# First version of a fused layer-norm block: 16-head causal attention with split-bf16 scores, plus an emulated fp8 dense branch, in hand-synchronised Bass

A Trainium2 kernel in raw Bass, reviewed for correctness before it was run.

## The reference

~~~python
import numpy as np
import jax
import jax.numpy as jnp
def _softmax(x, axis=-1):
    return jax.nn.softmax(x, axis=axis)
def _gelu(x):
    return jax.nn.gelu(x, approximate=True)
def _silu(x):
    return jax.nn.silu(x)
def _sigmoid(x):
    return jax.nn.sigmoid(x)
def _layernorm(x, axis=-1, eps=1e-05):
    m = jnp.mean(x, axis=axis, keepdims=True)
    v = jnp.var(x, axis=axis, keepdims=True)
    return (x - m) / jnp.sqrt(v + eps)
def _scatter_add(tgt, idx, src, axis=0):
    return tgt.at[idx].add(src)
def _segment_sum(src, seg, n):
    return jax.ops.segment_sum(src, seg, n)
kernel_name = 'mk_prb_d1_jaxref_r8_747e66'
def setup_inputs(seed: int=0):
    np.random.seed(seed)
    _w = jnp.asarray
    def _L0_attn_setup():
        import jax, jax.numpy as jnp
        import numpy as np
        D_MODEL = 128
        NUM_HEADS = 16
        D_K = D_MODEL // NUM_HEADS
        BATCH, SEQ = (2, 256)
        key = jax.random.key(seed)
        k = jax.random.split(key, 5)
        std = np.sqrt(2.0 / (D_MODEL + D_MODEL)).astype(np.float32)
        return {'x': jax.random.normal(k[0], (BATCH, SEQ, D_MODEL), dtype=jnp.float32), 'WQ': jax.random.normal(k[1], (D_MODEL, D_MODEL), dtype=jnp.float32) * std, 'WK': jax.random.normal(k[2], (D_MODEL, D_MODEL), dtype=jnp.float32) * std, 'WV': jax.random.normal(k[3], (D_MODEL, D_MODEL), dtype=jnp.float32) * std, 'WO': jax.random.normal(k[4], (D_MODEL, D_MODEL), dtype=jnp.float32) * std}
    _L0_attn_in = _L0_attn_setup()
    def _L0_ffn_setup():
        import jax, jax.numpy as jnp
        import numpy as np
        FEATURES = 128
        D_IN = 128
        def fp8_gemm_optimized(x, input_scale, kernel, kernel_scale):
            s_in = input_scale[0]
            s_k = kernel_scale[0]
            x_q = (x.astype(jnp.float32) / s_in).astype(jnp.float8_e4m3fn)
            k_q = (kernel.astype(jnp.float32) / s_k).astype(jnp.float8_e4m3fn)
            y = jnp.dot(x_q.astype(jnp.float32), k_q.astype(jnp.float32), preferred_element_type=jnp.float32)
            return y * (s_in * s_k)
        key = jax.random.key(seed)
        kx, kk, kb = jax.random.split(key, 3)
        x = jax.random.normal(kx, (4, 1024, D_IN), dtype=jnp.float32)
        limit = np.sqrt(6.0 / (D_IN + FEATURES)).astype(np.float32)
        kernel = jax.random.uniform(kk, (D_IN, FEATURES), dtype=jnp.float32, minval=-limit, maxval=limit).astype(jnp.bfloat16)
        input_scale = jnp.ones((1,), dtype=jnp.float32)
        kernel_scale = jnp.ones((1,), dtype=jnp.float32)
        bias = jnp.zeros((FEATURES,), dtype=jnp.bfloat16)
        return {'x': x, 'kernel': kernel, 'input_scale': input_scale, 'kernel_scale': kernel_scale, 'bias': bias}
    _L0_ffn_in = _L0_ffn_setup()
    _d = {'L0_attn_x': _L0_attn_in['x'], 'L0_attn_WQ': _L0_attn_in['WQ'], 'L0_attn_WK': _L0_attn_in['WK'], 'L0_attn_WV': _L0_attn_in['WV'], 'L0_attn_WO': _L0_attn_in['WO'], 'L0_ffn_kernel': _L0_ffn_in['kernel'], 'L0_ffn_input_scale': _L0_ffn_in['input_scale'], 'L0_ffn_kernel_scale': _L0_ffn_in['kernel_scale'], 'L0_ffn_bias': _L0_ffn_in['bias']}
    _x0 = _d['L0_attn_x']
    _d['L0_attn_x'] = jax.random.normal(jax.random.fold_in(jax.random.key(seed), 1), (2, 1024, 128), dtype=_x0.dtype)
    del _x0
    return _d
def reference(L0_attn_x, L0_attn_WQ, L0_attn_WK, L0_attn_WV, L0_attn_WO, L0_ffn_kernel, L0_ffn_input_scale, L0_ffn_kernel_scale, L0_ffn_bias):
    def _L0_attn_ref(x, WQ, WK, WV, WO):
        import jax, jax.numpy as jnp
        import numpy as np
        D_MODEL = 128
        NUM_HEADS = 16
        D_K = D_MODEL // NUM_HEADS
        BATCH, SEQ = (2, 256)
        B, S, E = x.shape
        mask = jnp.where(jnp.triu(jnp.ones((S, S), dtype=bool), k=1), -jnp.inf, 0.0).astype(x.dtype)
        def heads(W):
            return (x @ W).reshape(B, S, NUM_HEADS, D_K).transpose(0, 2, 1, 3)
        Q, K, V = (heads(WQ), heads(WK), heads(WV))
        score = jnp.einsum('bhqd,bhkd->bhqk', Q, K) / jnp.sqrt(jnp.asarray(D_K, x.dtype))
        score = score + mask
        score = score - jnp.max(score, axis=-1, keepdims=True)
        score = jnp.exp(score)
        score = score / jnp.sum(score, axis=-1, keepdims=True)
        out = jnp.einsum('bhqk,bhkd->bhqd', score, V)
        out = out.transpose(0, 2, 1, 3).reshape(B, S, E)
        return out @ WO
    def _L0_ffn_ref(x, kernel, input_scale, kernel_scale, bias):
        import jax, jax.numpy as jnp
        import numpy as np
        FEATURES = 128
        D_IN = 128
        def fp8_gemm_optimized(x, input_scale, kernel, kernel_scale):
            s_in = input_scale[0]
            s_k = kernel_scale[0]
            x_q = (x.astype(jnp.float32) / s_in).astype(jnp.float8_e4m3fn)
            k_q = (kernel.astype(jnp.float32) / s_k).astype(jnp.float8_e4m3fn)
            y = jnp.dot(x_q.astype(jnp.float32), k_q.astype(jnp.float32), preferred_element_type=jnp.float32)
            return y * (s_in * s_k)
        dtype = jnp.bfloat16
        x = x.astype(dtype)
        orig_shape = x.shape
        x2 = x.reshape(-1, x.shape[-1])
        y = fp8_gemm_optimized(x2, input_scale, kernel, kernel_scale)
        y = y.astype(dtype) + bias
        return y.reshape(orig_shape[:-1] + (FEATURES,))
    x = L0_attn_x
    xn = _layernorm(x, axis=-1)
    x = x + _L0_attn_ref(xn, L0_attn_WQ, L0_attn_WK, L0_attn_WV, L0_attn_WO) + _L0_ffn_ref(xn, L0_ffn_kernel, L0_ffn_input_scale, L0_ffn_kernel_scale, L0_ffn_bias)
    return x
_drawn_inputs = setup_inputs
def setup_inputs(seed=0):
    import zlib
    import numpy as np
    out = dict(_drawn_inputs(seed))
    spreads = {'L0_ffn_bias': (0.0, 0.1)}
    factors = {}
    for name, (base, spread) in spreads.items():
        noise = np.random.default_rng([zlib.crc32(name.encode()), seed]).standard_normal(out[name].shape)
        drawn = base * np.exp(spread * noise) if base else spread * noise
        out[name] = jnp.asarray(drawn.astype(out[name].dtype))
    for name, factor in factors.items():
        out[name] = (out[name] * factor).astype(out[name].dtype)
    return out
~~~

## The kernel

A first version; none has passed the check yet.

The kernel computes x + attention(LN(x)) + fp8-dense(LN(x)) on one core, taking heads four at a time in eight groups that alternate between two SBUF slots. Q and K are split into three bf16 parts, so a 72-row bf16 matmul reproduces fp32 scores. A first pass finds each query's maximum, which is fed back as three extra contraction rows so that Exp needs no bias. The maximum pass of group G+1 is interleaved on TensorE with the scores and values of group G, while GpSimd rounds the dense operands to e4m3fn values and the last group overlaps the dense and output projections.

~~~python
import concourse.bass as bass
from concourse import mybir
from contextlib import ExitStack
fp32 = mybir.dt.float32
bf16 = mybir.dt.bfloat16
fp8 = mybir.dt.float8e4
u32 = mybir.dt.uint32
ALU = mybir.AluOpType
ACT = mybir.ActivationFunctionType
AX = mybir.AxisListType
B, S, D = 2, 1024, 128
H = 16
DK = D // H
J = 4
GB = H // J
NG = B * GB
T = S // 128
C = 512
NC = S // C
TC = C // 128
NP = 3
SPLIT_ROWS = NP * NP * DK
PAD_ROWS = 96
MAX_ROWS = PAD_ROWS + NP
VW = 32
MASKED = -3.0e38
EPS = 1e-5
SCALE = float(DK) ** -0.5
BF16_ONES = 1.0019378662109375
FP8_TOP = 240.0
OVERFLOW = 7.3e35
P_RING = 6
S_RING = 2
A_RING = 3
def score_steps():
    steps = []
    for c in range(NC):
        first = TC * c
        for kb in range(first + 1):
            for pair in range(2):
                steps.append((c, [(C * n, 2 * pair + n, kb, 0, C, kb == first) for n in range(2)]))
        for pair in range(2):
            steps.append((c, [p for n in range(2) for p in (
                (C * n, 2 * pair + n, first + 1, 128, 384, True),
                (C * n + 384, 2 * pair + n, first + 3, 384, 128, True))]))
        steps.append((c, [(256 * j, j, first + 2, 256, 256, True) for j in range(J)]))
    return steps
def max_units():
    units = []
    for pair in (0, 2):
        for j in (pair, pair + 1):
            units.append((0, [(0, j, 3, 0, 4, True)], [(0, 1, 512, j, 3, None)]))
        for j in (pair, pair + 1):
            units.append((0, [(0, j, 2, 0, 3, True), (384, j, 0, 0, 1, True)],
                          [(0, 1, 384, j, 2, None), (384, 1, 128, j, 0, None)]))
        units.append((0, [(0, pair, 1, 0, 2, True), (256, pair + 1, 1, 0, 2, True)],
                      [(0, 2, 256, pair, 1, None)]))
    for pair in (0, 2):
        for j in (pair, pair + 1):
            for i in range(4, 8):
                units.append((1, [(0, j, i, 0, 4, False)], [(0, 1, 512, j, i, 0)]))
            units.append((1, [(0, j, 7, 4, 4, True)], [(0, 1, 512, j, 7, 1)]))
            units.append((1, [(0, j, 6, 4, 3, True), (384, j, 4, 4, 1, True)],
                          [(0, 1, 384, j, 6, 1), (384, 1, 128, j, 4, 1)]))
        units.append((1, [(0, pair, 5, 4, 2, True), (256, pair + 1, 5, 4, 2, True)],
                      [(0, 2, 256, pair, 5, 1)]))
    return units
STEPS = score_steps()
NSTEP = len(STEPS)
UNITS = max_units()
N0 = sum(c == 0 for c, _, _ in UNITS)
TURN = "turn"
RING = UNITS[:N0 + 4] + [(TURN, 0)] + [*UNITS[N0 + 4:], (TURN, 1)]
RING_ADD = -len(RING) % A_RING
NR = len(RING) + RING_ADD
Q0_FREE = sum(c == 0 for c, _ in STEPS)
K0_FREE = Q0_FREE + 2 * TC
VALUES = {}
_s = 0
while _s < NSTEP:
    _n = 1 if _s + 1 == NSTEP or STEPS[_s + 1][0] != STEPS[_s][0] else 2
    VALUES[_s + _n - 1 + 2] = list(range(_s, _s + _n))
    _s += _n
O0_DONE = Q0_FREE - 1 + 2
TURN1_PLACE = NSTEP - 1
FIRST_PLACE = 3
PLACES = {}
for _n in range(len(RING) - 1):
    PLACES.setdefault(FIRST_PLACE + _n * (TURN1_PLACE - FIRST_PLACE) // (len(RING) - 1), []).append(_n)
PLACES.setdefault(TURN1_PLACE, []).append(len(RING) - 1)
def attention_kernel(nc, x, wq, wk, wv, wo, wf, s_in, s_k, bias, out):
    ctx = ExitStack()
    with ctx:
        def sb(name, shape, dt):
            return ctx.enter_context(nc.sbuf_tensor(name, shape, dt))
        def sem(name):
            return ctx.enter_context(nc.semaphore(name))
        parts_dram = nc.dram_tensor("parts_dram", (2, NG, NP, 32, S), bf16, kind="Internal").ap()
        raw_dram = nc.dram_tensor("raw_dram", (NG, 128, S), fp32, kind="Internal").ap()
        xs = sb("xs", [128, B * T, D], fp32)
        xn = sb("xn", [128, B * T, D], fp32)
        stats = sb("stats", [128, B * T, 6], fp32)
        moments = sb("moments", [128, B * T, 2], fp32)
        std = sb("std", [128, B * T], fp32)
        rstd = sb("rstd", [128, B * T], fp32)
        eps = sb("eps", [128, 1], fp32)
        w_sb = sb("w_sb", [128, 4, D], fp32)
        w_qk = sb("w_qk", [128, 2, D], fp32)
        wf_sb = sb("wf_sb", [128, D], bf16)
        bias_sb = sb("bias_sb", [128, D], bf16)
        scales = sb("scales", [128, 2], fp32)
        inverse = sb("inverse", [128, 2], fp32)
        half_inverse = sb("half_inverse", [128, 2], fp32)
        scale_both = sb("scale_both", [128, 1], fp32)
        identf = sb("identf", [128, 128], fp32)
        identb = sb("identb", [128, 128], bf16)
        mask_qk = sb("mask_qk", [128, 128], bf16)
        mask_kq = sb("mask_kq", [128, 128], bf16)
        xnT = sb("xnT", [128, B * S], fp32)
        xnTb = sb("xnTb", [128, B * S], bf16)
        parts = sb("parts", [128, 2, NP, B * S], bf16)
        rest = sb("rest", [128, 2, C], fp32)
        qk1 = sb("qk1", [128, 2, S], fp32)
        v_all = sb("v_all", [128, NG, T, 32], fp32)
        xq = sb("xq", [128, B * S], bf16)
        kq = sb("kq", [128, D], bf16)
        f_a = sb("f_a", [128, C], fp32)
        f_b = sb("f_b", [128, C], fp32)
        f_c = sb("f_c", [128, C], fp32)
        f8_big = sb("f8_big", [128, C], fp8)
        f8_small = sb("f8_small", [128, C], fp8)
        qr = sb("qr", [128, 2, NC, J, C], bf16)
        kr = sb("kr", [128, 2, NC, J, C], bf16)
        vr = sb("vr", [128, 2, T, J, VW], fp32)
        probs = sb("probs", [128, P_RING, 2 * C], fp32)
        part_max = sb("part_max", [128, J * TC, 2], fp32)
        neg_max = sb("neg_max", [128, NC, J * TC], fp32)
        max_rest = sb("max_rest", [J * TC, 128], fp32)
        max_parts = sb("max_parts", [J * TC, NC, NP, 128], bf16)
        raw_sb = sb("raw_sb", [128, NC, C], fp32)
        att = sb("att", [128, NC * B, C], fp32)
        sums = sb("sums", [128, NC * B, C], fp32)
        y_sb = sb("y_sb", [128, 2, TC, D], bf16)
        ffn = sb("ffn", [128, B * T, D], bf16)
        y_out = sb("y_out", [128, NC * B, TC, D], fp32)
        ps = ctx.enter_context(nc.psum_tensor("ps", [128, 8, C], fp32))
        ps_scores = ps[:, 0:4, :].rearrange("p (s b) c -> p s (b c)", s=S_RING)
        ps_max = ps[:, 4:7, :]
        ps_out = ps[:, 7, :]
        x_loaded = [sem(f"x_loaded{b}") for b in range(B)]
        w_loaded = sem("w_loaded")
        f_loaded = sem("f_loaded")
        w_turned = sem("w_turned")
        consts_zero = sem("consts_zero")
        consts = sem("consts")
        rows_set = sem("rows_set")
        norm = sem("norm")
        std_ready = sem("std_ready")
        eps_set = sem("eps_set")
        xn_ready = sem("xn_ready")
        turned = sem("turned")
        xnT_ready = sem("xnT_ready")
        q_ready = sem("q_ready")
        k_ready = sem("k_ready")
        v_ready = sem("v_ready")
        hi_ready = sem("hi_ready")
        v_copied = sem("v_copied")
        qk1_ready = sem("qk1_ready")
        prep_chain = sem("prep_chain")
        parts_ready = sem("parts_ready")
        parts1_chain = sem("parts1_chain")
        g0_stored = [sem(f"g0_stored{c}") for c in range(NC)]
        stored = sem("stored")
        stored1 = sem("stored1")
        rows_loaded = [[sem(f"rows_loaded{s}{c}") for c in range(NC)] for s in range(2)]
        v_slot_ready = sem("v_slot_ready")
        scores_ready = sem("scores_ready")
        probs_ready = sem("probs_ready")
        probs_free = sem("probs_free")
        out_ready = sem("out_ready")
        out_free = sem("out_free")
        raw_stored = [sem(f"raw_stored{c}") for c in range(NC)]
        bank_ready = sem("bank_ready")
        bank_free = sem("bank_free")
        max_ready = sem("max_ready")
        max_chain = sem("max_chain")
        max_split = sem("max_split")
        max_rows = [sem(f"max_rows{c}") for c in range(NC)]
        quantised = sem("quantised")
        ffn_chain = sem("ffn_chain")
        ffn_ready = sem("ffn_ready")
        ffn_scaled = sem("ffn_scaled")
        ffn_done = sem("ffn_done")
        att_loaded = [sem(f"att_loaded{n}") for n in range(NC * B)]
        att_ready = sem("att_ready")
        fin_chain = sem("fin_chain")
        y_ready = sem("y_ready")
        y_used = sem("y_used")
        y_out_ready = sem("y_out_ready")
        out_stored = sem("out_stored")
        block = ctx.enter_context(nc.Block())
        x_tiles = x.rearrange("b (t p) d -> b p t d", p=128)
        out_tiles = out.rearrange("b (t p) d -> b p t d", p=128)
        NLOOP = (NG - 2) // 2
        @block.sync
        def _(sp):
            for b in range(B):
                sp.dma_start(xs[:, b * T:(b + 1) * T, :], x_tiles[b]).then_inc(x_loaded[b], 16)
                if b == 0:
                    for n, w in enumerate((wq, wk, wv)):
                        sp.dma_start(w_sb[:, n, :], w).then_inc(w_loaded, 16)
            def load_rows(G, s, c, what):
                if "q" in what:
                    for r in range(NP):
                        sp.dma_start(qr[24 * r:24 * r + 24, s, c, :, :],
                                     parts_dram[0, G].rearrange("p (d j) t -> (p d) j t", j=J)[:, :, c * C:(c + 1) * C]
                                     ).then_inc(rows_loaded[s][c], 16)
                if "k" in what:
                    for r in range(NP):
                        for p in range(NP):
                            o = 24 * r + DK * p
                            sp.dma_start(kr[o:o + DK, s, c, :, :],
                                         parts_dram[1, G, r].rearrange("(d j) t -> d j t", j=J)[:, :, c * C:(c + 1) * C]
                                         ).then_inc(rows_loaded[s][c], 16)
            for c in range(NC):
                sp.wait_ge(parts_ready, c + 1)
                for t in range(2):
                    sp.dma_start(parts_dram[t, 0, :, :, c * C:(c + 1) * C].rearrange("p r t -> r p t"),
                                 parts[0:32, t, :, c * C:(c + 1) * C]).then_inc(g0_stored[c], 16)
            for c in range(NC):
                sp.wait_ge(g0_stored[c], 32)
                if c == 0:
                    sp.wait_ge(rows_set, 2)
                load_rows(0, 0, c, "qk")
            sp.wait_ge(stored, 16 * 2 * NC * (GB - 1))
            for c in range(NC):
                load_rows(1, 1, c, "qk")
            def store_raw(G, c, done):
                sp.wait_ge(out_free, done + 1)
                sp.dma_start(raw_dram[G, :, c * C:(c + 1) * C], raw_sb[:, c, :]).then_inc(raw_stored[c], 16)
            def store_max_rows(G, s, c):
                sp.wait_ge(max_split, NC * G + c + 1)
                for p in range(NP):
                    sp.dma_start(qr[PAD_ROWS + p:PAD_ROWS + p + 1, s, c, :, :].rearrange("a j t -> a (j t)"),
                                 max_parts[:, c, p, :]).then_inc(max_rows[c], 16)
            def group(G, s, loads, maxima):
                if maxima:
                    pass
                if loads:
                    sp.wait_ge(scores_ready, NSTEP * G + Q0_FREE)
                    load_rows(G + 2, s, 0, "q")
                store_raw(G, 0, NC * G + 1)
                if maxima:
                    store_max_rows(G + 1, 1 - s, 0)
                if loads:
                    sp.wait_ge(scores_ready, NSTEP * G + K0_FREE)
                    load_rows(G + 2, s, 0, "k")
                    sp.wait_ge(scores_ready, NSTEP * (G + 1))
                    load_rows(G + 2, s, 1, "qk")
                if maxima:
                    store_max_rows(G + 1, 1 - s, 1)
            def group_end(G):
                store_raw(G, 1, NC * G + 2)
            for c in range(NC):
                store_max_rows(0, 0, c)
            sp.wait_ge(stored1, 16 * 2 * GB)
            with sp.Fori(0, NLOOP) as it:
                for s in range(2):
                    group(2 * it + s, s, True, True)
                    group_end(2 * it + s)
            group(NG - 2, 0, False, True)
            group_end(NG - 2)
            def load_att(b, c):
                src = raw_dram[b * GB:(b + 1) * GB, :, c * C:(c + 1) * C].rearrange("g (j r) t -> (g j) r t", j=J)
                n = b * NC + c
                sp.dma_start(att[:, n, :], src[:, 0:DK, :]).then_inc(att_loaded[n], 16)
                sp.dma_start(sums[:, n, :], src[:, DK:2 * DK, :]).then_inc(att_loaded[n], 16)
            for c in range(NC):
                sp.wait_ge(raw_stored[c], 16 * (GB + 1))
                load_att(0, c)
            group(NG - 1, 1, False, False)
            sp.wait_ge(raw_stored[0], 16 * (NG + 1))
            load_att(1, 0)
            def store_out(n):
                sp.wait_ge(y_out_ready, n + 1)
                b, c = divmod(n, NC)
                sp.dma_start(out_tiles[b, :, c * TC:(c + 1) * TC, :], y_out[:, n, :, :]).then_inc(out_stored, 16)
            store_out(0)
            store_out(1)
            group_end(NG - 1)
            sp.wait_ge(raw_stored[1], 16 * (NG + 1))
            load_att(1, 1)
            store_out(2)
            store_out(3)
            sp.wait_ge(out_stored, 16 * NC * B)
        @block.gpsimd
        def _(pool):
            pool.memset(identf[:], 0.0).then_inc(consts_zero, 1)
            pool.memset(identb[:], 0.0).then_inc(consts_zero, 1)
            pool.memset(mask_qk[:], 0.0).then_inc(consts_zero, 1)
            pool.memset(mask_kq[:], 0.0).then_inc(consts_zero, 1)
            pool.wait_ge(consts_zero, 4)
            for m in (identf, identb):
                pool.affine_select(out=m[:], in_=m[:], compare_op=ALU.not_equal, fill=1.0, base=0,
                                   pattern=[[-1, 128]], channel_multiplier=1).then_inc(consts, 1)
            pool.affine_select(out=mask_qk[:], in_=mask_qk[:], compare_op=ALU.is_ge, fill=MASKED, base=0,
                               pattern=[[-1, 128]], channel_multiplier=1).then_inc(consts, 1)
            pool.affine_select(out=mask_kq[:], in_=mask_kq[:], compare_op=ALU.is_ge, fill=MASKED, base=0,
                               pattern=[[1, 128]], channel_multiplier=-1).then_inc(consts, 1)
            pool.wait_ge(consts, 4)
            pool.memset(qr[64:PAD_ROWS].rearrange("p s c j t -> p (s c j t)").bitcast(u32), 0).then_inc(rows_set, 1)
            pool.wait_ge(rows_set, 2)
            pool.memset(vr[:], 1.0).then_inc(rows_set, 1)
            for n, w in enumerate((s_in, s_k)):
                pool.dma_start(scales[:, n:n + 1], w.rearrange("(a n) -> a n", a=1).broadcast_to([128, 1])).then_inc(f_loaded, 16)
            pool.dma_start(bias_sb[:], bias.rearrange("(a n) -> a n", a=1).broadcast_to([128, D])).then_inc(f_loaded, 16)
            pool.dma_start(wf_sb[:], wf).then_inc(f_loaded, 16)
            pool.dma_start(w_sb[:, 3, :], wo).then_inc(f_loaded, 16)
            for c in range(NC):
                pool.wait_ge(parts_ready, c + 1)
                for t in range(2):
                    for g in range(1, GB):
                        pool.dma_start(parts_dram[t, g, :, :, c * C:(c + 1) * C].rearrange("p r t -> r p t"),
                                       parts[32 * g:32 * g + 32, t, :, c * C:(c + 1) * C]).then_inc(stored, 16)
            def copy_v(G, s):
                pool.tensor_copy(vr[:, s, :, :, 0:DK],
                                 v_all[:, G, :, :].rearrange("p t (j d) -> p t j d", j=J)).then_inc(v_slot_ready, 1)
            pool.wait_ge(v_copied, 2)
            pool.wait_ge(rows_set, 3)
            copy_v(0, 0)
            copy_v(1, 1)
            done = 0
            for t in range(2):
                pool.wait_ge(qk1_ready, 2 * (NC - 1) + t + 1)
                src = qk1[:, t, :]
                to = [parts[:, t, p, S:2 * S] for p in range(NP)]
                for step in range(4):
                    if step == 0:
                        ins = pool.tensor_copy(to[0], src)
                    elif step == 1:
                        ins = pool.tensor_tensor(src, src, to[0], ALU.subtract)
                    elif step == 2:
                        ins = pool.tensor_copy(to[1], src)
                    else:
                        ins = pool.tensor_tensor(to[2], src, to[1], ALU.subtract)
                    done += 1
                    ins.then_inc(parts1_chain, 1)
                    pool.wait_ge(parts1_chain, done)
                for g in range(GB):
                    pool.dma_start(parts_dram[t, GB + g].rearrange("p r t -> r p t"),
                                   parts[32 * g:32 * g + 32, t, :, S:2 * S]).then_inc(stored1, 16)
            pool.wait_ge(f_loaded, 16 * 5)
            pool.wait_ge(norm, 3)
            pool.wait_ge(xnT_ready, B * NC)
            pool.tensor_copy(xnTb[:], xnT[:]).then_inc(ffn_chain, 1)
            pool.wait_ge(ffn_chain, 1)
            done = 1
            work = [(wf_sb[:, :], kq[:, :], 1)] + [
                (xnTb[:, n * C:(n + 1) * C], xq[:, n * C:(n + 1) * C], 0) for n in range(B * NC)]
            count = 0
            for src, dst, n in work:
                w = src.shape[1]
                a, bb, cc, big, small = f_a[:, 0:w], f_b[:, 0:w], f_c[:, 0:w], f8_big[:, 0:w], f8_small[:, 0:w]
                for ins in (
                    lambda: pool.tensor_scalar(a, src, half_inverse[:, n:n + 1], FP8_TOP, ALU.mult, ALU.min),
                    lambda: pool.tensor_scalar(a, a, -FP8_TOP, None, ALU.max),
                    lambda: pool.tensor_copy(big, a, saturate=False),
                    lambda: pool.tensor_copy(cc, big),
                    lambda: pool.tensor_scalar(bb, cc, -0.5, 0.5, ALU.max, ALU.min),
                    lambda: pool.tensor_tensor(cc, cc, bb, ALU.subtract),
                    lambda: pool.tensor_scalar(cc, cc, 2.0, None, ALU.mult),
                    lambda: pool.tensor_scalar(a, src, inverse[:, n:n + 1], 1.0, ALU.mult, ALU.min),
                    lambda: pool.tensor_scalar(a, a, -1.0, None, ALU.max),
                    lambda: pool.tensor_copy(small, a, saturate=False),
                    lambda: pool.tensor_tensor(cc, cc, small, ALU.add),
                    lambda: pool.tensor_scalar(a, cc, OVERFLOW, None, ALU.mult),
                    lambda: pool.tensor_tensor(bb, a, a, ALU.subtract),
                ):
                    ins().then_inc(ffn_chain, 1)
                    done += 1
                    pool.wait_ge(ffn_chain, done)
                pool.tensor_tensor(dst, cc, bb, ALU.add).then_inc(quantised, 1)
                count += 1
                pool.wait_ge(quantised, count)
            def next_v(G, s):
                pool.wait_ge(probs_free, NSTEP * (G + 1) + P_RING)
                copy_v(G + 2, s)
            with pool.Fori(0, NLOOP) as it:
                for s in range(2):
                    next_v(2 * it + s, s)
            for n in range(B * NC):
                pool.wait_ge(ffn_scaled, n + 1)
                pool.tensor_tensor(ffn[:, n * TC:(n + 1) * TC, :], y_sb[:, n % 2, :, :],
                                   bias_sb[:, :].unsqueeze(1).broadcast_to([128, TC, D]), ALU.add).then_inc(ffn_done, 1)
        @block.scalar
        def _(act):
            act.wait_ge(w_loaded, 48)
            for n in range(2):
                act.activation(w_qk[:, n, :].rearrange("p (g d j) -> p g d j", g=GB, j=J),
                               w_sb[:, n, :].rearrange("p (g j d) -> p g d j", g=GB, j=J), ACT.Copy).then_inc(w_turned, 1)
            for b in range(B):
                act.wait_ge(norm, b + 1)
                act.wait_ge(eps_set, 1)
                act.activation(std[:, b * T:(b + 1) * T], moments[:, b * T:(b + 1) * T, 1], ACT.Sqrt,
                               bias=eps[:, 0:1]).then_inc(std_ready, 1)
                for c in range(NC):
                    n = b * NC + c
                    act.wait_ge(turned, n + 1)
                    act.activation(xnT[:, n * C:(n + 1) * C], ps[:, n, :], ACT.Copy).then_inc(xnT_ready, 1)
                for c in range(NC):
                    n = b * NC + c
                    bq, bk, bv = PREP_BANKS[n]
                    if b == 0:
                        act.wait_ge(q_ready, n + 1)
                        act.activation(parts[:, 0, 0, n * C:(n + 1) * C], ps[:, bq, :], ACT.Copy).then_inc(hi_ready, 1)
                        act.wait_ge(k_ready, n + 1)
                        act.activation(parts[:, 1, 0, n * C:(n + 1) * C], ps[:, bk, :], ACT.Copy).then_inc(hi_ready, 1)
                    else:
                        act.wait_ge(q_ready, n + 1)
                        act.activation(qk1[:, 0, c * C:(c + 1) * C], ps[:, bq, :], ACT.Copy).then_inc(qk1_ready, 1)
                        act.wait_ge(k_ready, n + 1)
                        act.activation(qk1[:, 1, c * C:(c + 1) * C], ps[:, bk, :], ACT.Copy).then_inc(qk1_ready, 1)
                    act.wait_ge(v_ready, n + 1)
                    act.activation(
                        v_all[:, b * GB:(b + 1) * GB, c * TC:(c + 1) * TC, :],
                        ps[:, bv, :].rearrange("p (t g e) -> p g t e", t=TC, g=GB), ACT.Copy).then_inc(v_copied, 1)
            def exp_step(G, n, step):
                act.wait_ge(scores_ready, n + 1)
                act.wait_ge(probs_free, n + 1)
                act.activation(probs[:, step % P_RING, :], ps_scores[:, step % S_RING, :], ACT.Exp,
                               scale=SCALE).then_inc(probs_ready, 1)
            def copy_out(G, c):
                act.wait_ge(out_ready, NC * G + c + 1)
                act.wait_ge(raw_stored[c], 16 * (G + 1))
                act.activation(raw_sb[:, c, :], ps_out, ACT.Copy).then_inc(out_free, 1)
            def group(G, last=False):
                for step in range(2, NSTEP):
                    exp_step(G, NSTEP * G + step, step)
                    if step == O0_DONE:
                        copy_out(G, 0)
                if not last:
                    for step in range(2):
                        exp_step(G, NSTEP * (G + 1) + step, step)
                    copy_out(G, 1)
            act.sem_inc(probs_free, P_RING)
            act.sem_inc(out_free, 1)
            act.sem_inc(raw_stored[0], 16)
            act.sem_inc(raw_stored[1], 16)
            for step in range(2):
                exp_step(0, step, step)
            with act.Fori(0, NLOOP) as it:
                for s in range(2):
                    group(2 * it + s)
            group(NG - 2)
            for step in range(2, 7):
                exp_step(NG - 1, NSTEP * (NG - 1) + step, step)
            copy_out(NG - 1, 0)
            for step in range(7, NSTEP):
                exp_step(NG - 1, NSTEP * (NG - 1) + step, step)
                n = step - 7
                if n < B * NC:
                    act.wait_ge(ffn_ready, n + 1)
                    if n >= 2:
                        act.wait_ge(ffn_done, n - 1)
                    act.activation(y_sb[:, n % 2, :, :], ps_max[:, 0, :].rearrange("p (t d) -> p t d", d=D),
                                   ACT.Copy, scale=scale_both[:, 0:1]).then_inc(ffn_scaled, 1)
            copy_out(NG - 1, 1)
        @block.vector
        def _(dve):
            dve.memset(eps[:], EPS).then_inc(eps_set, 1)
            dve.memset(kr[64:128].rearrange("p s c j t -> p (s c j t)").bitcast(fp32), BF16_ONES).then_inc(rows_set, 1)
            chain = 0
            def link(ins):
                nonlocal chain
                chain += 1
                ins.then_inc(prep_chain, 1)
                dve.wait_ge(prep_chain, chain)
            def layer_norm(b):
                dve.wait_ge(x_loaded[b], 16)
                tiles = range(b * T, (b + 1) * T)
                for n in tiles:
                    last = dve.bn_stats(stats[:, n, :], xs[:, n, :])
                link(last)
                for n in tiles:
                    last = dve.bn_aggr(moments[:, n, :], stats[:, n, :])
                last.then_inc(norm, 1)
                dve.wait_ge(std_ready, b + 1)
                link(dve.reciprocal(rstd[:, b * T:(b + 1) * T], std[:, b * T:(b + 1) * T]))
                for n in tiles:
                    dve.tensor_scalar(xn[:, n, :], xs[:, n, :], moments[:, n, 0:1], rstd[:, n:n + 1],
                                      ALU.subtract, ALU.mult).then_inc(xn_ready, 1)
            def split(c):
                for t in range(2):
                    bank = PREP_BANKS[c][t]
                    cols = slice(c * C, (c + 1) * C)
                    dve.wait_ge(hi_ready, 2 * c + t + 1)
                    link(dve.tensor_tensor(rest[:, t, :], ps[:, bank, :], parts[:, t, 0, cols], ALU.subtract))
                    link(dve.tensor_copy(parts[:, t, 1, cols], rest[:, t, :]))
                    last = dve.tensor_tensor(parts[:, t, 2, cols], rest[:, t, :], parts[:, t, 1, cols], ALU.subtract)
                    if t == 0:
                        link(last)
                    else:
                        last.then_inc(parts_ready, 1)
            layer_norm(0)
            for c in range(NC):
                split(c)
            layer_norm(1)
            dve.wait_ge(f_loaded, 16 * 5)
            link(dve.reciprocal(inverse[:], scales[:]))
            link(dve.tensor_scalar(half_inverse[:], inverse[:], 0.5, None, ALU.mult))
            dve.tensor_tensor(scale_both[:], scales[:, 0:1], scales[:, 1:2], ALU.mult).then_inc(norm, 1)
            CHAIN = 2 * 4 + 1
            def maxima(G):
                links = 0
                def linked(ins):
                    nonlocal links
                    links += 1
                    ins.then_inc(max_chain, 1)
                    dve.wait_ge(max_chain, CHAIN * G + links)
                for n, unit in enumerate(RING):
                    dve.wait_ge(bank_ready, NR * G + n + 1)
                    bank = ps_max[:, n % A_RING, :]
                    if unit[0] == TURN:
                        c = unit[1]
                        rows = bank[0:J * TC, 0:128]
                        if not (isinstance(G, int) and G == 0):
                            dve.wait_ge(max_rows[c], 16 * NP * G)
                        to = [max_parts[:, c, p, :] for p in range(NP)]
                        linked(dve.tensor_copy(to[0], rows))
                        ins = dve.tensor_tensor(max_rest[:], rows, to[0], ALU.subtract)
                        linked(ins)
                        dve.sem_inc(bank_free, 1 + (RING_ADD if n == len(RING) - 1 else 0))
                        linked(dve.tensor_copy(to[1], max_rest[:]))
                        linked(dve.tensor_tensor(to[2], max_rest[:], to[1], ALU.subtract))
                        dve.sem_inc(max_split, 1)
                        continue
                    c, _, reductions = unit
                    for col, segs, length, j, i, part in reductions:
                        src = bank[:, col:col + segs * length].rearrange("p (a b) -> p a b", a=segs)
                        at = J * 0 + j * TC + i % TC
                        end = at + TC * (segs - 1) + 1
                        if part is None:
                            last = dve.tensor_reduce(neg_max[:, 0, at:end:TC], src, AX.X, ALU.max, negate=True)
                        else:
                            last = dve.tensor_reduce(part_max[:, at:end:TC, part], src, AX.X, ALU.max)
                    last.then_inc(bank_free, 1)
                    if n == N0 - 1:
                        dve.wait_ge(bank_free, NR * G + n + 1 + A_RING)
                        dve.sem_inc(max_ready, 1)
                    if n == len(RING) - 2:
                        dve.wait_ge(bank_free, NR * G + n + 1 + A_RING)
                        linked(dve.tensor_reduce(neg_max[:, 1, :], part_max[:], AX.X, ALU.max, negate=True))
                        dve.sem_inc(max_ready, 1)
            dve.sem_inc(bank_free, A_RING)
            maxima(0)
            with dve.Fori(0, NLOOP) as it:
                for s in range(2):
                    maxima(2 * it + s + 1)
            maxima(NG - 1)
            fin = 0
            def fin_link(ins):
                nonlocal fin
                fin += 1
                ins.then_inc(fin_chain, 1)
                dve.wait_ge(fin_chain, fin)
            def finish_att(n):
                dve.wait_ge(att_loaded[n], 32)
                fin_link(dve.reciprocal(sums[:, n, :], sums[:, n, :]))
                dve.tensor_tensor(att[:, n, :], att[:, n, :], sums[:, n, :], ALU.mult).then_inc(att_ready, 1)
            def finish_out(n):
                dve.wait_ge(y_ready, n + 1)
                tiles = slice(n * TC, (n + 1) * TC)
                ins = dve.tensor_tensor(y_out[:, n, :, :], ps_max[:, 1 + n % 2, :].rearrange("p (t d) -> p t d", d=D),
                                        xs[:, tiles, :], ALU.add)
                ins.then_inc(y_used, 1)
                dve.wait_ge(y_used, n + 1)
                dve.wait_ge(ffn_done, n + 1)
                dve.tensor_tensor(y_out[:, n, :, :], y_out[:, n, :, :], ffn[:, tiles, :], ALU.add).then_inc(y_out_ready, 1)
            finish_att(0)
            finish_att(1)
            finish_out(0)
            finish_out(1)
            finish_att(2)
            finish_out(2)
            finish_att(3)
            finish_out(3)
        @block.tensor
        def _(pe):
            pe.wait_ge(consts, 4)
            pe.wait_ge(w_loaded, 48)
            pe.wait_ge(w_turned, 2)
            for b in range(B):
                for c in range(NC):
                    n = b * NC + c
                    for i in range(TC):
                        pe.wait_ge(xn_ready, n * TC + i + 1)
                        last = pe.transpose(ps[:, n, i * 128:(i + 1) * 128], xn[:, n * TC + i, :], identf[:])
                    last.then_inc(turned, 1)
                for c in range(NC):
                    n = b * NC + c
                    bq, bk, bv = PREP_BANKS[n]
                    pe.wait_ge(xnT_ready, n + 1)
                    if n >= 2:
                        if n == 2:
                            pe.wait_ge(parts_ready, 1)
                            pe.wait_ge(v_copied, 1)
                        if n == 3:
                            pe.wait_ge(parts_ready, 2)
                            pe.wait_ge(v_copied, 2)
                    moving = xnT[:, n * C:(n + 1) * C]
                    pe.matmul(ps[:, bq, :], w_qk[:, 0, :], moving, start=True, stop=True).then_inc(q_ready, 1)
                    pe.matmul(ps[:, bk, :], w_qk[:, 1, :], moving, start=True, stop=True).then_inc(k_ready, 1)
                    for i in range(TC):
                        last = pe.matmul(ps[:, bv, i * 128:(i + 1) * 128], xnT[:, (n * TC + i) * 128:(n * TC + i + 1) * 128],
                                         w_sb[:, 2, :], start=True, stop=True)
                    last.then_inc(v_ready, 1)
            def ring_unit(G, s, n):
                unit = RING[n]
                bank = ps_max[:, n % A_RING, :]
                if unit[0] == TURN:
                    c = unit[1]
                    pe.wait_ge(max_ready, NC * G + c + 1)
                    pe.wait_ge(bank_free, NR * G + n + 1)
                    pe.transpose(bank[0:J * TC, 0:128], neg_max[:, c, :], identf[:]).then_inc(
                        bank_ready, 1 + (RING_ADD if n == len(RING) - 1 else 0))
                    return
                c, pieces, _ = unit
                if n == 0 or n == N0:
                    half = G // 2 if isinstance(G, int) else None
                pe.wait_ge(bank_free, NR * G + n + 1)
                for col, j, i, k0, nk, diag in pieces:
                    width = nk * 128
                    q0 = (i % TC) * 128
                    last = pe.matmul(bank[:, col:col + width], qr[0:PAD_ROWS, s, i // TC, j, q0:q0 + 128],
                                     kr[0:PAD_ROWS, s, k0 // TC, j, (k0 % TC) * 128:(k0 % TC) * 128 + width],
                                     start=True, stop=not diag)
                    if diag:
                        last = pe.matmul(bank[:, col + width - 128:col + width], identb[:], mask_qk[:],
                                         start=False, stop=True)
                last.then_inc(bank_ready, 1)
            def pass_a(G, s, turn, ns):
                for n in ns:
                    if n == 0:
                        pe.wait_ge(rows_loaded[s][0], 16 * 12 * (turn + 1))
                    if n == N0:
                        pe.wait_ge(rows_loaded[s][1], 16 * 12 * (turn + 1))
                    ring_unit(G, s, n)
            def scores(G, s, n, step):
                c, pieces = STEPS[step]
                if step == 0 or step == Q0_FREE:
                    pe.wait_ge(max_rows[c], 16 * NP * (G + 1))
                if not (isinstance(n, int) and n < S_RING):
                    pe.wait_ge(probs_ready, n + 1 - S_RING)
                for col, j, kb, q0, width, diag in pieces:
                    to = ps_scores[:, step % S_RING, :]
                    last = pe.matmul(to[:, col:col + width],
                                     kr[0:MAX_ROWS, s, kb // TC, j, (kb % TC) * 128:(kb % TC) * 128 + 128],
                                     qr[0:MAX_ROWS, s, c, j, q0:q0 + width], start=True, stop=not diag)
                    if diag:
                        last = pe.matmul(to[:, col:col + 128], identb[:], mask_kq[:], start=False, stop=True)
                last.then_inc(scores_ready, 1)
            def values(G, s, place):
                steps = VALUES.get(place)
                if steps is None:
                    return
                c = STEPS[steps[0]][0]
                first, final = steps[0] in (0, Q0_FREE), steps[-1] in (Q0_FREE - 1, NSTEP - 1)
                if steps[0] == 0:
                    pe.wait_ge(v_slot_ready, G + 1)
                if first:
                    pe.wait_ge(out_free, NC * G + c + 1)
                pe.wait_ge(probs_ready, NSTEP * G + steps[-1] + 1)
                todo = sorted(((k, step, p) for step in steps for k, p in enumerate(
                    sorted(STEPS[step][1], key=lambda p: (p[2], p[1])))), key=lambda e: (e[2][2], e[2][1]))
                for m, (_, step, (col, j, kb, q0, width, _)) in enumerate(todo):
                    ins = pe.matmul(ps_out[32 * j:32 * j + 32, q0:q0 + width], vr[:, s, kb, j, :],
                                    probs[:, step % P_RING, col:col + width], start=(kb == 0), stop=(kb == TC * c + 2),
                                    skip_group_check=True)
                if final:
                    ins.then_inc(out_ready, 1)
                    pe.wait_ge(out_ready, NC * G + c + 1)
                    pe.sem_inc(probs_free, len(steps))
                else:
                    ins.then_inc(probs_free, len(steps))
            def group(G, s, turn, following=True, extra=None):
                for place in range(2, NSTEP + 2):
                    if place < NSTEP:
                        scores(G, s, NSTEP * G + place, place)
                    elif following:
                        scores(G + 1, 1 - s, NSTEP * (G + 1) + place - NSTEP, place - NSTEP)
                    if following:
                        pass_a(G + 1, 1 - s, turn, PLACES.get(place, []))
                    values(G, s, place)
                    if extra:
                        extra(place)
            pe.wait_ge(v_copied, B * NC)
            pass_a(0, 0, 0, range(len(RING)))
            for step in range(2):
                scores(0, 0, step, step)
            with pe.Fori(0, NLOOP) as it:
                for s in range(2):
                    group(2 * it + s, s, it + s)
            group(NG - 2, 0, NG // 2 - 1)
            def dense(n):
                if n == 0:
                    pe.wait_ge(bank_free, NR * NG + A_RING)
                    pe.wait_ge(quantised, 1 + B * NC)
                else:
                    pe.wait_ge(ffn_scaled, n)
                for i in range(TC):
                    t = n * TC + i
                    last = pe.matmul(ps_max[:, 0, i * 128:(i + 1) * 128], xq[:, t * 128:(t + 1) * 128], kq[:],
                                     start=True, stop=True)
                last.then_inc(ffn_ready, 1)
            def project(n):
                pe.wait_ge(att_ready, n + 1)
                if n >= 2:
                    pe.wait_ge(y_used, n - 1)
                if n == 0:
                    pe.wait_ge(f_loaded, 16 * 5)
                for i in range(TC):
                    last = pe.matmul(ps_max[:, 1 + n % 2, i * 128:(i + 1) * 128], att[:, n, i * 128:(i + 1) * 128],
                                     w_sb[:, 3, :], start=True, stop=True)
                last.then_inc(y_ready, 1)
            def last_group_extra(place):
                if 7 <= place < 7 + B * NC:
                    dense(place - 7)
                if place == 11:
                    project(0)
                if place == 13:
                    project(1)
            group(NG - 1, 1, 0, following=False, extra=last_group_extra)
            project(2)
            project(3)
PREP_BANKS = [(4, 5, 6), (7, 0, 1), (4, 5, 6), (7, 0, 1)]
_INS = ['L0_attn_x', 'L0_attn_WQ', 'L0_attn_WK', 'L0_attn_WV', 'L0_attn_WO', 'L0_ffn_kernel',
        'L0_ffn_input_scale', 'L0_ffn_kernel_scale', 'L0_ffn_bias']
def kernel(**inputs):
    import numpy as _np
    import concourse.bacc as _bacc
    from concourse import mybir as _mybir
    from concourse.bass_utils import run_bass_kernel_spmd as _run
    nc = _bacc.Bacc("TRN2", target_bir_lowering=False, num_devices=1)
    arrays, args = {}, []
    for name in _INS:
        a = _np.ascontiguousarray(inputs[name])
        arrays[f"in_{name}"] = a
        args.append(nc.dram_tensor(f"in_{name}", a.shape, _mybir.dt.from_np(a.dtype), kind="ExternalInput").ap())
    out = nc.dram_tensor("out", (B, S, D), fp32, kind="ExternalOutput").ap()
    attention_kernel(nc, *args, out)
    r = _run(nc, [arrays], core_ids=[0])
    return r.results[0]["out"]
~~~

## The check

The check is the build for the chip, then a run in the instruction-level simulator with its race detector on. The run must end, and the outputs must be finite and agree with the reference within bounds. The ways it can end:

A. it passes
B. a data race: two accesses to the same memory (SBUF, PSUM or DRAM) that nothing orders, a PSUM bank conflict among them
C. a semaphore race: a wait that different increments can meet, or an increment or clear that is not ordered with a wait and can change what the wait sees
D. deadlock or hang: instructions wait on each other for ever, whether the build finds the cycle, the simulator stops, or the run times out
E. NaN or inf turns up in an output or on the way
F. wrong values: finite, but they differ from the reference by more than the check allows
G. a read of memory that was never written or still holds another tile's data, or an access out of bounds
H. the build refuses the kernel: no space, an operand or instruction that the hardware rules do not allow, or a check of the builder such as low-precision accumulation
I. the chip stops the program with an error

## The review, before the run

**Static counts.** `score_steps` gives 5 + 13, so NSTEP = 18, Q0_FREE = 5 and K0_FREE = 13. Steps 5..12 are the last readers of `kr` chunk 0, which matches K0_FREE. `max_units` gives 10 + 26, so RING = 38, RING_ADD = 1 and NR = 39.

**Maximum ring, banks 4..6.** PE waits `bank_free >= NR*G+n+1`. With the initial 3, that means unit n-3 is done.
- Across groups, n=0 of the next group needs 40 = 3+37, so unit 36, the last user of ring bank 0, is finished. n=1 needs 41, and TURN 1's double increment gives 42.
- `dense(0)` waits for 39*8+3 = 315, exactly the final total.
- `CHAIN = 9` equals 4+4+1 linked instructions.
- `neg_max` is rewritten only after `bank_ready` has shown the transpose done. `max_parts` is rewritten only after `max_rows[c] >= 48*G`.

**Scores, probs, values.** PE waits `probs_ready >= n-1` for two score slots, and ACT waits `probs_free >= n+1` with 6 preset. 18 is a multiple of both 2 and 6, so slots line up across groups. At place 14 the needed exp(12) wants 7 steps freed, and places 3..12 have freed 11. Every step fills all 1024 columns before Exp reads them.

**Bank 7.** The first values of each chunk wait for `out_free`. Starts fall on kb=0 over all 512 columns. The Trainium skill's PSUM page says a start clears bits per bank and quadrant, so the four heads in four quadrants do not disturb each other. The diagonal mask matmul directly follows its own start, before the next piece starts in that bank.

**Row slots.** The q load waits for 18G+5, k chunk 0 for 18G+13, and chunk 1 for 18(G+1). Each slot and chunk gets 3+9 = 12 DMAs, matching `16*12*(turn+1)`. Turns run `it` for slot 1, `it+1` for slot 0, and 3 for group 7.
- Maximum rows 96..98 of the other slot are written after all scores of G-1. For G=6, without the load waits, `out_free >= 14` and `max_split` give that order.
- Maximum-pass reads stop at row 96, so they are disjoint from those DMAs.

**Semaphore ambiguity.** Shared DMA semaphores are awaited at full totals: `stored` 192, `stored1` 128, `f_loaded` 80, `max_rows` 48 per group. Successive `raw_stored[c]` DMAs are serialised by ACT's wait in `copy_out`. `rows_set` value 2 can only be the qr and kr memsets, because Pool waits for 2 before the third increment.

**Prep banks.** n=1 reuses banks 0 and 1 after `xnT_ready >= 2`. n=2 and n=3 wait on `parts_ready` and `v_copied`. PE waits `v_copied >= 4` before the main work; this also covers Pool's later `copy_v` of batch 1 transitively.

**Deadlock.** Scores of G+1 at place 18 need the chunk-0 maximum rows, turned at place 8. SP reaches that store after `copy_out(G,0)`, which needs only place 6. In the tail, dense 0..3 and ACT steps 7..10 alternate without a cycle. `store_out(0)` and `store_out(1)` need projections at places 11 and 13, before `group_end(7)`.

**Uninitialised reads and space.** qr rows 72..95 are zero, and kr rows 72..98 are packed bf16 ones (0x3F803F80). vr columns 8..31 stay 1.0 for the sums. SBUF totals about 193 KB per partition, below the limit on the SBUF page of the Trainium skill.

**Numerics.** Nine part products recover fp32 scores. Masked scores stay near -3e38, which is finite, and Exp gives 0. The fp8 emulation uses 2·fp8(v/2) above 1 and fp8(v) below. 7.3e35 overflows only beyond 448, far from layer-norm values.

**Least trust.** The DMAs whose two sides differ in shape: `max_parts[:, c, p, :]` as [16,128] into [1,2048], and `src[:, 0:DK, :]` as [16,8,512] into [128,512]. Element order is right on both, but no line shows that the builder accepts them. `saturate=False` and increments above 1 on compute instructions share that doubt. The interleaved DRAM column halves also rely on exact overlap tests.

A 62%, B 7%, C 6%, D 5%, E 2%, F 5%, G 2%, H 10%, I 1%

Forecast: A

## The result

The version passed the check.

## Why

The check passed. Why it passed has to be read from the code, since no earlier try and no run with a part left out is shown. All the slips below are counted on paper and were not run.

**Maximum ring.** RING has 38 entries over three banks, so without padding a new group would not meet the banks in step. `RING_ADD = -len(RING) % A_RING` adds 1, and NR is 39.
- Unit 0 of the next group waits for 39(G+1)+1, which is 3 preset + 39G + 37. So unit 36, the last user of the same bank, is done.
- Had the increments and waits used 38, unit 1 of the next group would wait for entries 0..36 alone. PE could then write ring bank 1 while VectorE still reads TURN 1 there. Unit 36 would still be safe, because PE's TURN 1 waits for `max_ready`, which VectorE raises after that unit's reduction.
- In the turn, `dve.sem_inc(bank_free, ...)` comes after the linked subtract, the last reader of the bank.

**probs ring.** In the final values of a chunk, `pe.wait_ge(out_ready, NC * G + c + 1)` stands before `pe.sem_inc(probs_free, len(steps))`. Otherwise `ins.then_inc(probs_free, len(steps))` sits on the matmul itself. A slot is thus freed only after its read completes. A bare `sem_inc` without the wait could free it early.

**Row slots.** `load_rows(G + 2, s, 0, "q")` follows `scores_ready` 18G+5. The chunk-0 keys follow 18G+13, because steps 5..12 still read them. Releasing both at 18G+5 would let a DMA overwrite `kr` under steps 5..12. PE waits `16 * 12 * (turn + 1)`, the full three q and nine k DMAs.

**Constant rows.** SP waits `rows_set` 2. Pool's own `pool.wait_ge(rows_set, 2)` before the `vr` memset makes that value mean the `qr` and `kr` memsets only. Without it, two Pool increments could meet the wait while VectorE still fills `kr`.

**Bank 7.** `pe.wait_ge(out_free, NC * G + c + 1)` holds the first values of a chunk until the previous copy-out. Starts fall on kb=0, where every head covers all 512 columns of its own 32 partitions.

**Progress.** Place 18 needs chunk-0 maximum rows. TURN 0 is ring index 14 and falls in place 8. Before that store SP waits for `scores_ready` 18G+5, in the groups that load, and for `copy_out(G, 0)`, which place 6 makes possible. Place 5 of the next group needs chunk-1 rows, turned at place 17.

**Numbers.** `kr` rows 72..98 hold packed bf16 ones, and `qr` rows 72..95 hold zero, so the padding adds nothing. Numerator and sum come from the same `probs`, so one shift per query cancels between them.

**What is not settled.** That cancellation also means agreement says little about how exact the maximum rows are. Another query's finite maximum would cancel too, unless Exp overflowed or lost too much. The order of `max_parts` is therefore supported by reading: row j*TC + i%TC flattens to the (j, t) order of `qr`. The path above 448 in the fp8 emulation rests on `OVERFLOW`; no run is shown that exercises it. The error margin inside the bounds is not reported.

## On a chip

The Trainium skill's page "ScalarE: Activation LUTs" gives a measured Exp error of up to 165 ULP over [1,2) and a loose budget for Sqrt; how far the simulator models those tables is not shown. Nothing shown settles how GpSimd's `saturate=False` fp8 casts round on the chip, and no chip run or timing is given.

## The review in hindsight

The forecast A was right. The deciding step was counting each ring across the group boundary with its preset and final increments: "n=1 needs 41, and TURN 1's double increment gives 42." The same treatment of `probs_free`, `scores_ready` and `rows_loaded`, and the tracing of places 6, 8 and 18, covered the main race and deadlock cases.

Its distrust of the DMAs with differing shapes, of `saturate=False` and of increments above 1 was fair: no line settled what the builder accepts. The pass now shows that it accepts them.

One argument was longer than needed. For G=6 the review leans on "`out_free >= 14` and `max_split`". The loop covers groups 0..5, and SP's `group(5)` already waited `scores_ready` 108 through `sp.wait_ge(scores_ready, NSTEP * (G + 1))`. That one wait orders the slot-1 maximum rows directly.

Its numerics paragraph did not say that the per-query shift cancels between values and sums, which is what makes small errors in the maximum harmless here.

## What to carry to other kernels

When a ring's sequence repeats, count the wait of the first entries of the next round against the last users of the same slots, with presets and padding included. When several engines raise one semaphore, check that a value can be reached by one set of increments only; a wait on the raising engine can secure that. Free a slot from the last instruction that reads it, or after a wait for its completion. Where a quantity cancels in the result, agreement with the reference is weak evidence for its layout, so check that by index.
